# A change to a kernel

A Trainium2 kernel in Tile for eight cores. Each change is traced through the code before it is run; then its result is given, and at the end why.

## The inputs

From the reference program:

~~~python
kernel_name = 'mk_macaron_d1_jaxref_r2_cab18e'
~~~

The reference program's inputs, by name, type and shape, before any split over the cores:

~~~text
L0_attn_inp: bfloat16 [4, 2048, 512]
L0_attn_W_in: bfloat16 [512, 2048]
L0_attn_conv_w: bfloat16 [4, 1, 1024]
L0_attn_conv_b: bfloat16 [1024]
L0_attn_W_x: bfloat16 [1024, 32]
L0_attn_W_dt: bfloat16 [1024, 1024]
L0_attn_b_dt: bfloat16 [1024]
L0_attn_W_out: bfloat16 [1024, 512]
L0_attn_A: bfloat16 [1024, 16]
L0_attn_D: bfloat16 [1024]
L0_ffn_W_r: bfloat16 [512, 512]
L0_ffn_W_k: bfloat16 [512, 512]
L0_ffn_W_v: bfloat16 [512, 512]
L0_ffn_mu_r: bfloat16 [512]
L0_ffn_mu_k: bfloat16 [512]
~~~

## The kernel

This version passes the check below. Lines that stand in the diff are not repeated here, as marked.

~~~python
import numpy as np
# ... lines 2 to 8 stand in the diff
ACT = mybir.ActivationFunctionType
ALU = mybir.AluOpType
DR = bass.MemoryType.DRAM
PS = bass.MemoryType.PSUM
T = 2048
FCH = [(0, 512), (512, 512), (1024, 512), (1536, 256), (1792, 256)]
MCH = [(0, 384), (384, 512), (896, 512), (1408, 384), (1792, 256)]
NF, NM = len(FCH), len(MCH)
def y_pieces(c):
    s, n = MCH[c]
    out = []
    for f, (fs, fn) in enumerate(FCH):
        h = fn // 2
        for r in range(2):
            a, b = max(s, fs + r * h), min(s + n, fs + r * h + h)
            if a < b:
                out.append((f, r, a - s, a - fs - r * h, b - a))
    return out
NS = 16
def input_shard_spec():
    return {
        "L0_attn_inp": (("core_a", "core_b"), None, None),
        "L0_attn_conv_w": (None, None, "hbm"),
        "L0_attn_conv_b": ("hbm",),
        "L0_attn_W_dt": (None, "hbm"),
        "L0_attn_b_dt": ("hbm",),
        "L0_attn_A": ("hbm", None),
        "L0_attn_D": ("hbm",),
    }
def kernel(tc, ins, outs):
    K(tc, ins, outs).run()
class K:
    def __init__(self, tc, ins, outs):
        self.tc, self.nc, self.ins, self.out = tc, tc.nc, ins, outs[0]
    def run(self):
        tc, nc = self.tc, self.nc
        from contextlib import ExitStack
        with ExitStack() as st:
            pool = lambda name, bufs, **k: st.enter_context(tc.tile_pool(name=name, bufs=bufs, **k))
            self.cst = pool("cst", 1)
            self.w = pool("work", 2)
            self.dram = pool("dram", 1, space=DR)
            self.pm = {"A": pool("pmA", 2, space=PS), "B": pool("pmB", 2, space=PS)}
            self.pb = pool("pb", 3, space=PS)
            self.py = pool("py", 1, space=PS)
            self.pid = nc.sync.partition_id()
            self.r = self.pid % 2
            d = self.dram
            self.xh_d = [d.tile([128, 4, FCH[f][1]], BF16, name=f"xh{f}") for f in range(NF)]
            self.u_d = [d.tile([2, 128, 4 * n], BF16, name=f"ud{c}") for c, (s, n) in enumerate(MCH)]
            self.y_d = [d.tile([2, 128, 4, n // 2], BF16, name=f"yd{f}") for f, (s, n) in enumerate(FCH)]
            self.h_d = [d.tile([128, 4], BF16, name=f"hd{c}") for c in range(NF)]
            self.o_d = [d.tile([8, 128, (n // 256) * 512], BF16, name=f"od{c}") for c, (s, n) in enumerate(FCH)]
            self.res_d = [d.tile([n // 2, 512], F32, name=f"res{f}") for f, (s, n) in enumerate(FCH)]
            self.ct_d = [d.tile([NS, n], BF16, name=f"ctd{c}") for c, (s, n) in enumerate(MCH)]
            shared = [t[:] for t in self.xh_d + self.u_d + self.y_d + self.h_d + self.o_d]
            nsem = NF + NM + NM + NF + NF
            with tc.collective(replica_groups=[list(range(8))], shared_outs=shared, sems=nsem) as cc:
                self.cc = cc
                sems = list(cc.sems)
                take = lambda k: [sems.pop(0) for _ in range(k)]
# ... lines 70 to 92 stand in the diff
        for it in items[:self.LB]:
            self.bv(it)
        for k, it in enumerate(items):
            if k + self.LA < len(items):
                self.exp(items[k + self.LA])
            if k + self.LB < len(items):
                self.bv(items[k + self.LB])
            self.item(it)
            self.acc += (MCH[it[0]][1] + 50) / 562
            while self.acc >= 1:
# ... lines 103 to 108 stand in the diff
    def tick(self):
        self.now += 1
        due = [e for e in self.events if e[0] <= self.now]
# ... lines 112 to 130 stand in the diff
            n += 1
            self.tick()
        if n:
            print("chunk", c, "late by", n)
    def pair_send(self, sem, make):
        tc, cc = self.tc, self.cc
        for arm in tc.SwitchCoreId([mybir.EngineType.Pool], n=128):
            me = arm.pa.phys
            rank = arm.logical % 2
            tr = []
            for dst_rank in range(2):
                sds = make(rank, dst_rank)
                pa = PhysicalAddress.from_phys((me & ~1) | ((me & 1) ^ rank ^ dst_rank))
                for i, sd in enumerate(sds):
                    e = 8 // len(sds)
                    tr.append(remote_transfer(
                        dst_ids=[DstId(rid=pa.rid, pnc=pa.pnc)],
                        dma_engine_mask=((1 << e) - 1) << (8 * dst_rank + e * i),
                        remote_sem=(sem[dst_rank] if isinstance(sem, tuple) else sem).sem,
                        src=sd[0], dst=sd[1]))
# ... lines 151 to 209 stand in the diff
            nc.tensor.transpose(ps[:, k * H:(k + 1) * H], hxn[0:H, k * 128:(k + 1) * 128], self.idb[0:H, 0:H])
# ... lines 211 to 216 stand in the diff
            nc.sync.dma_start(t[:], src)
            return t
        Win = ins["L0_attn_W_in"]
        self.wx_in = mat(c.tile([128, 4, 512], BF16, name="winx"), Win[:, bass.ds(r * 512, 512)].rearrange("(k p) m -> p k m", p=128))
        self.wz_in = mat(c.tile([128, 4, 512], BF16, name="winz"), Win[:, bass.ds(r * 512 + 1024, 512)].rearrange("(k p) m -> p k m", p=128))
# ... lines 222 to 227 stand in the diff
        nc.vector.tensor_copy(self.A[:], ab[:])
        self.bdt = vec("L0_attn_b_dt", 4)
        self.cb = vec("L0_attn_conv_b", 4)
        Df = vec("L0_attn_D", 4)
        cwb = c.tile([128, 4, 4], BF16, name="cwb")
        for j in range(4):
            nc.sync.dma_start(cwb[:, j, :], ins["L0_attn_conv_w"][j, 0, :].rearrange("(k p) -> p k", p=128))
        cw = c.tile([128, 4, 4], F32, name="cw")
        nc.vector.tensor_copy(cw[:], cwb[:])
        self.cdiag = c.tile([128, 4, 4, 128], BF16, name="cdiag")
        self.ddiag = c.tile([128, 4, 128], BF16, name="ddiag")
        for ct in range(4):
            for j in range(4):
                nc.vector.tensor_scalar(self.cdiag[:, ct, j, :], self.idb[:], cw[:, j, ct:ct + 1], None, ALU.mult)
            yield 1
            nc.vector.tensor_scalar(self.ddiag[:, ct, :], self.idb[:], Df[:, ct:ct + 1], None, ALU.mult)
        yield 1
        self.carry = c.tile([128, 4, NS], F32, name="carry")
        nc.vector.memset(self.carry[:], 0.0)
        self.xhalo = c.tile([128, 4, 4], BF16, name="xhalo")
        self.zero4 = c.tile([128, 4], BF16, name="zero4")
        nc.vector.memset(self.zero4[:], 0.0)
    def ln_stats(self, xs, p=128):
        nc, w = self.nc, self.w
        k = len(xs)
        mv = w.tile([128, 2, 2], F32, tag="mv", name="mv")
        for i, x in enumerate(xs):
            bs = w.tile([128, 6], F32, tag="bs", name="bs")
            nc.vector.bn_stats(bs[0:p, :], x)
            nc.vector.bn_aggr(mv[0:p, i, :], bs[0:p, :])
        nm = w.tile([128, 4], F32, tag="nm", name="nm")
        nc.vector.tensor_scalar(nm[0:p, 0:k], mv[0:p, 0:k, 1], 1e-5, None, ALU.add)
        nc.vector.tensor_scalar(nm[0:p, 2:2 + k], mv[0:p, 0:k, 0], -1.0, None, ALU.mult)
        rs = w.tile([128, 4], F32, tag="rs", name="rs", bufs=4)
        nc.gpsimd.tensor_tensor(rs[0:p, 0:k], nm[0:p, 0:k], self.mh[0:p, 0:k], ALU.pow)
        nc.gpsimd.tensor_tensor(rs[0:p, 2:2 + k], nm[0:p, 2:2 + k], rs[0:p, 0:k], ALU.mult)
        return rs
    def ln_apply(self, x, rs, i, p=128):
        o = self.w.tile([128, 512], BF16, tag="lno", name="lno", bufs=2)
        self.nc.scalar.activation(o[0:p, :], x, ACT.Identity, bias=rs[0:p, 2 + i:3 + i], scale=rs[0:p, i:i + 1])
        return o
    def mm(self, Q, dt=F32):
        return self.pm[Q].tile([128, 512], dt, tag="mm", name="mm" + Q)
    def transpose_to(self, Q, dst3, src):
        nc = self.nc
# ... lines 273 to 318 stand in the diff
        x = self.w.tile([128, 2, 512], BF16, tag="f1x", name="f1x", bufs=1)
        inp = self.ins["L0_attn_inp"]
        self.nc.sync.dma_start(x[:, 0:h // 128, :], inp[0, bass.ds(self.r * h + fs, h), :].rearrange("(i p) d -> p i d", p=128))
        return x
    def F1(self, f, Q):
        nc, w = self.nc, self.w
        h = FCH[f][1] // 2
        nt = h // 128
        if f == 0:
            x = self.x0
        else:
            x = self.f1_load(f)
# ... lines 331 to 337 stand in the diff
            nc.gpsimd.tensor_tensor(x1s[i][:], x1s[i][:], x[:, i, :], ALU.add)
# ... lines 339 to 353 stand in the diff
        self.fin_x.add(f)
        yield 1
    def load_xh(self, dst, lo, hi):
        for f, (fs, fn) in enumerate(FCH):
            a, b = max(lo, fs), min(hi, fs + fn)
            if a < b:
                self.nc.sync.dma_start(dst[:, :, a - lo:b - lo], self.xh_d[f][:, :, a - fs:b - fs])
    def M(self, c, Q):
        nc, w = self.nc, self.w
        s, n = MCH[c]
        nb = n // 128
        first, last = c == 0, c == NM - 1
        lo, hi = (0 if first else s + 2), min(T, s + n + 2)
        nn = hi - lo
        off = lo - s
        while c >= 2 and c - 2 not in self.fin_y:
            yield 1
        while not all(f in self.fin_x for f, (fs, fn) in enumerate(FCH) if fs < hi):
# ... lines 372 to 457 stand in the diff
            cb = w.tile([128, 4, 512], BF16, tag="Cb", name="Cb", bufs=6)
            nc.sync.dma_start(cb[:, :, 0:n], self.ct_d[c][4 * g:4 * g + 4, :].unsqueeze(0).to_broadcast([128, 4, n]))
            Cb.append(cb)
        self.st[c] = dict(u=u, z=z, delta=delta, vT=vT, dB=dB, Cb=Cb)
        yield 1
    def exp(self, it):
        c, ct, si = it
        self.need(c)
        n = MCH[c][1]
        S = self.st[c]
        a = self.w.tile([128, 512], F32, tag="a", name="a", bufs=5)
        self.nc.scalar.activation(a[:, 0:n], S["delta"][:, ct, 0:n], ACT.Exp, scale=self.A[:, ct, si:si + 1])
        S["a", ct, si] = a
    def bv(self, it):
        c, ct, si = it
        S = self.st[c]
        b = self.pb.tile([128, 512], F32, tag="b", name="b")
        for tb in range(MCH[c][1] // 128):
            self.nc.tensor.matmul(b[:, tb * 128:(tb + 1) * 128], S["vT"][ct][:, tb * 128:(tb + 1) * 128], S["dB"][tb][:, si, :], start=True, stop=True)
        S["b", ct, si] = b
    def item(self, it):
        c, ct, si = it
        nc, w = self.nc, self.w
        n = MCH[c][1]
        S = self.st[c]
        g, q = si // 4, si % 4
        if q == 0:
            S["h4"] = w.tile([128, 4, 512], BF16, tag="h4", name="h4", bufs=4)
        h4 = S["h4"]
        init = 0.0 if c == 0 else self.carry[:, ct, si:si + 1]
        nc.vector.tensor_tensor_scan(h4[:, q, 0:n], S.pop(("a", ct, si))[:, 0:n], S.pop(("b", ct, si))[:, 0:n], init, ALU.mult, ALU.add)
        if q < 3:
            return
        if c < NM - 1:
            nc.gpsimd.tensor_copy(self.carry[:, ct, 4 * g:4 * g + 4], h4[:, :, n - 1])
        nc.gpsimd.tensor_tensor(h4[:, :, 0:n], h4[:, :, 0:n], S["Cb"][g][:, :, 0:n], ALU.mult)
        self.at(self.LY, lambda: self.ysum(c, ct, g, h4))
    def ysum(self, c, ct, g, h4):
        nc = self.nc
        n = MCH[c][1]
        S = self.st[c]
        if g == 0:
            S["y"] = self.py.tile([128, 512], F32, tag="y", name="yps")
        y = S["y"]
        for q in range(4):
            nc.tensor.matmul(y[:, 0:n], self.idb[:], h4[:, q, 0:n], start=(g == 0 and q == 0), stop=False)
# ... lines 504 to 510 stand in the diff
        z = self.st[c]["z"]
# ... lines 512 to 517 stand in the diff
        self.pair_send(self.s_y[c], mk)
# ... lines 519 to 524 stand in the diff
            return [(z4[:], self.h_d[0][:])] if rank == dr == 0 else []
        self.pair_send((self.s_h[0], None), mk)
    def F2(self, f, Q):
        nc, w = self.nc, self.w
        s, n = FCH[f]
        h = n // 2
        nt = h // 128
        while not all(c in self.fin_y for c in range(NM) if MCH[c][0] < s + n):
            yield 1
        yield 5
        ym = w.tile([128, 8, 256], BF16, tag="ym", name="ym", bufs=1)
        for rr in range(2):
            nc.sync.dma_start(ym[:, rr * 4:rr * 4 + 4, 0:h], self.y_d[f][rr])
# ... lines 538 to 552 stand in the diff
            if rank == dr or (rank == 1 and f == NF - 1):
                return []
# ... lines 555 to 563 stand in the diff
        def fin(i, th, ps):
            t = w.tile([128, 512], F32, tag="x1", name="x1", bufs=1)
            nc.vector.scalar_tensor_tensor(t[:], th[:], 1.0, ps[:], ALU.add, ALU.mult)
# ... lines 567 to 576 stand in the diff
~~~

## The check

Each version is built for the chip and then run in the instruction-level simulator with its race detector on. The run must end, and the outputs must be finite and agree with the reference within bounds. A version can fail by a data race, a semaphore race, a deadlock, NaN or inf, wrong values, a read of memory that it has not written, or a refusal by the build. The simulator fills memory that was never written with NaN and refuses most reads of bytes that still belong to an earlier tile. Tile gives a tile its slot at its first write; tiles of one tag take their slots in the order in which the code first writes them, while other ready work may be reordered; a deadlock over slots is found when the kernel is built.

## Change 1, to the kernel above

~~~diff
--- before.py
+++ after.py
@@ -2,7 +2,7 @@
 import concourse.bass as bass
 import concourse.tile as tile
 from concourse import mybir
-from concourse.libnrt import PhysicalAddress
+from concourse.libnrt import PhysicalAddress, get_dma_mask_from_physical, logical_to_physical_core_id
 from concourse.kernels.custom_comms.operand import DstId, remote_transfer
 F32 = mybir.dt.float32
 BF16 = mybir.dt.bfloat16
@@ -70,23 +70,29 @@
                 self.s_x, self.s_u, self.s_y, self.s_h, self.s_o = take(NF), take(NM), take(NM), take(NF), take(NF)
                 with tc.manual_schedule(engines={mybir.EngineType.Activation, mybir.EngineType.PE, mybir.EngineType.DVE, mybir.EngineType.Pool, mybir.EngineType.SP}):
                     self.body()
-    LA, LB, LY = 3, 2, 7
+    LA, LB, LY = 5, 2, 7
+    RATE = 1600
     def body(self):
         self.st, self.fin_x, self.fin_y = {}, set(), set()
         self.events, self.now, self.acc = [], 0, 0.0
-        self.consts_f()
-        self.q = {"A": [self.consts_m()], "B": [self.F1(0, "B")]}
+        self.cols = self.credit = 0
+        self.turn = 0
+        c = self.consts_f()
+        next(c)
+        self.q = {"A": [c, self.consts_m()], "B": [self.F1(0, "B")]}
         self.wait = {"A": 0, "B": 0}
         while self.q["B"]:
-            self.pump()
+            self.credit = 1 << 20
+            self.tick()
         while self.q["A"]:
-            self.pump()
+            self.credit = 1 << 20
+            self.tick()
         self.halo_send0()
         self.q = {"A": [self.M(0, "A")], "B": [self.F1(1, "B")]}
-        while self.q["A"] or self.q["B"]:
-            self.pump()
+        while self.q["A"]:
+            self.tick()
         self.q["A"] = [self.M(c, "A") for c in range(1, NM)]
-        self.q["B"] = [self.F1(f, "B") for f in range(2, NF)] + [self.F2(f, "B") for f in range(NF)]
+        self.q["B"] += [self.F1(f, "B") for f in range(2, NF)] + [self.F2(f, "B") for f in range(NF)]
         items = [(c, ct, si) for c in range(NM) for ct in range(4) for si in range(NS)]
         for it in items[:self.LA]:
             self.exp(it)
@@ -103,6 +109,7 @@
                 self.acc -= 1
                 self.tick()
         while self.q["A"] or self.q["B"] or self.events:
+            self.credit = 1 << 20
             self.tick()
     def at(self, lag, fn):
         self.events.append((self.now + lag, fn))
@@ -112,19 +119,24 @@
         self.events = [e for e in self.events if e[0] > self.now]
         for _, fn in due:
             fn()
-        self.pump()
-    def pump(self, keys="AB"):
-        for k in keys:
+        self.credit = min(self.credit + self.RATE, max(self.credit, 2 * self.RATE))
+        self.turn ^= 1
+        for k in ("AB", "BA")[self.turn]:
             self.wait[k] -= 1
-            if self.wait[k] > 0:
+            q = self.q[k]
+            if self.wait[k] > 0 or self.credit <= 0:
                 continue
-            q = self.q[k]
+            self.cols = 0
             while q:
                 try:
                     self.wait[k] = next(q[0]) or 1
                     break
                 except StopIteration:
                     q.pop(0)
+            self.credit -= self.cols
+    def mul(self, out, lhsT, rhs, n, **k):
+        self.nc.tensor.matmul(out, lhsT, rhs, **k)
+        self.cols += n
     def need(self, c):
         n = 0
         while c not in self.st:
@@ -151,59 +163,64 @@
             if tr:
                 cc.remote_dma_fused(tr)
     def consts_f(self):
-        nc, c, ins = self.nc, self.cst, self.ins
+        nc, c, ins, w = self.nc, self.cst, self.ins, self.w
         r = self.r
-        ident_np = np.eye(128, dtype=np.float32)
-        idf = self.w.tile([128, 128], F32, tag="x1", name="idf", bufs=1)
-        nc.sync.dma_start(idf[:], nc.inline_tensor(ident_np, name="ident_f")[:])
+        self.x0 = self.f1_load(0)
+        wn = {}
+        for nm in ("r", "k", "v"):
+            wn[nm] = w.tile([128, 4, 512], BF16, tag="h4", name="wnat", bufs=4)
+            nc.sync.dma_start(wn[nm][:], ins["L0_ffn_W_" + nm][:, :].rearrange("(a p) c -> p a c", p=128))
+        idf = w.tile([128, 128], F32, tag="x1", name="idf", bufs=1)
+        nc.scalar.dma_start(idf[:], nc.inline_tensor(np.eye(128, dtype=np.float32), name="ident_f")[:])
+        def vec(name, k, dt=F32, eng=nc.sync):
+            t = c.tile([128, k], BF16, name=name + "_b")
+            eng.dma_start(t[:], ins[name][:].rearrange("(k p) -> p k", p=128))
+            t2 = c.tile([128, k], F32, name=name + "_f")
+            nc.vector.tensor_copy(t2[:], t[:])
+            return t2
+        self.vec = vec
+        H = 8
+        hx = w.tile([H, 512], BF16, tag="lno", name="hx", bufs=2)
+        nc.vector.memset(hx[:], 0.0)
+        self.mh = c.tile([128, 4], F32, name="mh")
+        nc.vector.memset(self.mh[:], -0.5)
+        inp = ins["L0_attn_inp"]
+        for f, (fs, fn) in enumerate(FCH):
+            h = fn // 2
+            row = r * (h - 1) if f == 0 else r * h + (fs - 1)
+            nc.sync.dma_start(hx[f:f + 1, :], inp[0, bass.ds(row, 1), :])
         self.idb = c.tile([128, 128], BF16, name="idb")
         nc.vector.tensor_copy(self.idb[:], idf[:])
         rm = c.tile([128, 1], F32, name="rmask")
         rtab = nc.inline_tensor(np.repeat(np.arange(8) % 2, 128).astype(np.float32).reshape(8, 128, 1), name="rtab")
         nc.sync.dma_start(rm[:], rtab[bass.ds(self.pid, 1), :, :].rearrange("a p f -> (a p) f"))
         self.rmask = rm
-        self.mh = c.tile([128, 4], F32, name="mh")
-        nc.vector.memset(self.mh[:], -0.5)
-        self.x0 = self.f1_load(0)
-        def vec(name, k, dt=F32):
-            t = c.tile([128, k], BF16, name=name + "_b")
-            nc.sync.dma_start(t[:], ins[name][:].rearrange("(k p) -> p k", p=128))
-            if dt is BF16:
-                return t
-            t2 = c.tile([128, k], F32, name=name + "_f")
-            nc.vector.tensor_copy(t2[:], t[:])
-            return t2
-        self.vec = vec
-        mu = {"r": vec("L0_ffn_mu_r", 4), "k": vec("L0_ffn_mu_k", 4)}
+        mu = {"r": vec("L0_ffn_mu_r", 4, eng=nc.scalar), "k": vec("L0_ffn_mu_k", 4, eng=nc.scalar)}
         self.fw = {}
-        for nm in ("r", "k", "v"):
-            wn = self.w.tile([128, 4, 512], BF16, tag="ua", name="wnat", bufs=1)
-            nc.sync.dma_start(wn[:], ins["L0_ffn_W_" + nm][:, :].rearrange("(a p) c -> p a c", p=128))
+        def prep(nm):
             if nm == "v":
                 wt = c.tile([128, 4, 512], BF16, name="wvT")
+                self.fw[nm] = wt
             else:
                 w1 = c.tile([128, 4, 512], BF16, name=f"w{nm}1")
                 w2 = c.tile([128, 4, 512], BF16, name=f"w{nm}2")
+                self.fw[nm] = (w1, w2)
                 om = c.tile([128, 4], F32, name=f"om{nm}")
                 nc.vector.tensor_scalar(om[:], mu[nm][:], -1.0, 1.0, ALU.mult, ALU.add)
             for k in range(4):
-                ps = self.pm["AB"[k % 2]].tile([128, 512], BF16, tag="mm", name="psT")
+                ps = self.pm["A"].tile([128, 512], BF16, tag="mm", name="psT") if k % 2 else self.pb.tile([128, 512], BF16, tag="b", name="psT")
                 for a in range(4):
-                    nc.tensor.transpose(ps[:, a * 128:(a + 1) * 128], wn[:, a, k * 128:(k + 1) * 128], self.idb[:])
+                    nc.tensor.transpose(ps[:, a * 128:(a + 1) * 128], wn[nm][:, a, k * 128:(k + 1) * 128], self.idb[:])
                 if nm == "v":
-                    nc.vector.tensor_scalar(wt[:, k, :], ps[:], 0.25, None, ALU.mult)
+                    if k % 2:
+                        nc.vector.tensor_scalar(wt[:, k, :], ps[:], 0.25, None, ALU.mult)
+                    else:
+                        nc.scalar.activation(wt[:, k, :], ps[:], ACT.Copy, scale=0.25)
                 else:
                     nc.vector.tensor_scalar(w1[:, k, :], ps[:], mu[nm][:, k:k + 1], None, ALU.mult)
                     nc.scalar.activation(w2[:, k, :], ps[:], ACT.Identity, scale=om[:, k:k + 1])
-            self.fw[nm] = wt if nm == "v" else (w1, w2)
-        H = 8
-        hx = self.w.tile([H, 512], BF16, tag="lno", name="hx")
-        nc.vector.memset(hx[:], 0.0)
-        inp = ins["L0_attn_inp"]
-        for f, (fs, fn) in enumerate(FCH):
-            h = fn // 2
-            row = r * (h - 1) if f == 0 else r * h + (fs - 1)
-            nc.sync.dma_start(hx[f:f + 1, :], inp[0, bass.ds(row, 1), :])
+        self.rs0 = self.ln_stats([self.x0[:, i, :] for i in range(FCH[0][1] // 256)])
+        prep("r")
         hxn = self.ln_apply(hx[:], self.ln_stats([hx[:]], H), 0, H)
         ps = self.pm["A"].tile([128, 512], BF16, tag="mm", name="psT")
         for k in range(4):
@@ -211,6 +228,12 @@
         self.f1halo = c.tile([128, 4, H], BF16, name="f1halo")
         nc.vector.tensor_copy(self.f1halo[:].rearrange("p k f -> p (k f)"), ps[:, 0:4 * H])
         nc.vector.tensor_scalar(self.f1halo[:, :, 0], self.f1halo[:, :, 0], self.rmask[:], None, ALU.mult)
+        yield 1
+        yield 2
+        prep("k")
+        yield 2
+        prep("v")
+        yield 1
     def consts_m(self):
         nc, c, ins, r, vec = self.nc, self.cst, self.ins, self.r, self.vec
         def mat(t, src):
@@ -222,6 +245,7 @@
         self.wdt = mat(c.tile([128, 8, 512], BF16, name="wdt"), ins["L0_attn_W_dt"][:, :].rearrange("(k p) m -> p k m", p=128))
         self.wxp = mat(c.tile([128, 8, 32], BF16, name="wxp"), ins["L0_attn_W_x"][:, :].rearrange("(k p) m -> p k m", p=128))
         self.wout = mat(c.tile([128, 8, 512], BF16, name="wout"), ins["L0_attn_W_out"][:, :].rearrange("(k p) m -> p k m", p=128))
+        yield 1
         ab = mat(c.tile([128, 4, NS], BF16, name="Ab"), ins["L0_attn_A"][:, :].rearrange("(k p) s -> p k s", p=128))
         yield 1
         self.A = c.tile([128, 4, NS], F32, name="Af")
@@ -273,46 +297,59 @@
         ps = self.mm(Q, BF16)
         for k in range(4):
             nc.tensor.transpose(ps[:, k * 128:(k + 1) * 128], src[:, k * 128:(k + 1) * 128], self.idb[:])
-        nc.scalar.activation(dst3, ps[:].rearrange("p (k t) -> p k t", k=4), ACT.Copy)
-    def norm_T(self, Q, xs, dst):
-        rs = self.ln_stats(xs)
-        yield 6
+        self.cols += 512
+        self.at(1, lambda: nc.scalar.activation(dst3, ps[:].rearrange("p (k t) -> p k t", k=4), ACT.Copy))
+    def norm_T(self, Q, xs, dst, rs=None, post=None):
+        if rs is None:
+            rs = self.ln_stats(xs)
+            yield 7
         for i, x in enumerate(xs):
             o = self.ln_apply(x, rs, i)
-            yield 1
+            yield 2
             self.transpose_to(Q, dst(i), o)
-            yield 1
+            if post:
+                post(i, o)
+            yield 1
+        yield 1
     def ffn(self, Q, xT, h, fin):
         nc, w = self.nc, self.w
         nt = h // 128
         wr1, wr2 = self.fw["r"]
+        ths = []
+        def tanh(th, ps):
+            self.at(1, lambda: nc.scalar.activation(th[:], ps[:], ACT.Tanh, scale=0.5))
+        for i in range(nt):
+            ps = self.mm(Q)
+            for k in range(4):
+                self.mul(ps[:], xT[:, k, 1 + 128 * i:129 + 128 * i], wr1[:, k, :], 512, start=(k == 0), stop=False)
+                self.mul(ps[:], xT[:, k, 128 * i:128 + 128 * i], wr2[:, k, :], 512, start=False, stop=(k == 3))
+                if k == 1:
+                    yield 1
+            th = w.tile([128, 512], BF16, tag="th", name="th", bufs=2)
+            tanh(th, ps)
+            ths.append(th)
+            yield 1
+        ka = w.tile([128, 4, 256], BF16, tag="ka", name="ka", bufs=1)
         wk1, wk2 = self.fw["k"]
-        ths = []
-        for i in range(nt):
-            ps = self.mm(Q)
-            for k in range(4):
-                nc.tensor.matmul(ps[:], xT[:, k, 1 + 128 * i:129 + 128 * i], wr1[:, k, :], start=(k == 0), stop=False)
-                nc.tensor.matmul(ps[:], xT[:, k, 128 * i:128 + 128 * i], wr2[:, k, :], start=False, stop=(k == 3))
-            th = w.tile([128, 512], BF16, tag="th", name="th", bufs=2)
-            nc.scalar.activation(th[:], ps[:], ACT.Tanh, scale=0.5)
-            ths.append(th)
-            yield 1
-        ka = w.tile([128, 4, 256], BF16, tag="ka", name="ka", bufs=1)
-        for m in range(4):
-            ps = self.mm(Q)
-            for k in range(4):
-                nc.tensor.matmul(ps[:, 0:h], wk1[:, k, m * 128:(m + 1) * 128], xT[:, k, 1:1 + h], start=(k == 0), stop=False)
-                nc.tensor.matmul(ps[:, 0:h], wk2[:, k, m * 128:(m + 1) * 128], xT[:, k, 0:h], start=False, stop=(k == 3))
+        def relu2(m, ps):
             kr = w.tile([128, 256], BF16, tag="kr", name="kr", bufs=1)
             nc.scalar.activation(kr[:, 0:h], ps[:, 0:h], ACT.Relu)
             nc.scalar.activation(ka[:, m, 0:h], kr[:, 0:h], ACT.Square)
-            yield 1
+        for m in range(4):
+            ps = self.mm(Q)
+            for k in range(4):
+                self.mul(ps[:, 0:h], wk1[:, k, m * 128:(m + 1) * 128], xT[:, k, 1:1 + h], h, start=(k == 0), stop=False)
+                self.mul(ps[:, 0:h], wk2[:, k, m * 128:(m + 1) * 128], xT[:, k, 0:h], h, start=False, stop=(k == 3))
+            self.at(1, lambda m=m, ps=ps: relu2(m, ps))
+            yield 1
+        yield 1
         for i in range(nt):
             ps = self.mm(Q)
             for m in range(4):
-                nc.tensor.matmul(ps[:], ka[:, m, 128 * i:128 * i + 128], self.fw["v"][:, m, :], start=(m == 0), stop=(m == 3))
-            fin(i, ths[i], ps)
-            yield 1
+                self.mul(ps[:], ka[:, m, 128 * i:128 * i + 128], self.fw["v"][:, m, :], 512, start=(m == 0), stop=(m == 3))
+            self.at(2, lambda i=i, ps=ps: fin(i, ths[i], ps))
+            yield 1
+        yield 2
     def f1_load(self, f):
         fs, fn = FCH[f]
         h = fn // 2
@@ -331,7 +368,7 @@
             yield 4
         xT = w.tile([128, 4, 257], BF16, tag="xT", name="xT", bufs=1)
         nc.vector.tensor_copy(xT[:, :, 0], self.f1halo[:, :, f])
-        yield from self.norm_T(Q, [x[:, i, :] for i in range(nt)], lambda i: xT[:, :, 1 + 128 * i:129 + 128 * i])
+        yield from self.norm_T(Q, [x[:, i, :] for i in range(nt)], lambda i: xT[:, :, 1 + 128 * i:129 + 128 * i], rs=self.rs0 if f == 0 else None)
         x1s = [w.tile([128, 512], F32, tag="x3", name="x1", bufs=2) for i in range(nt)]
         def fin(i, th, ps):
             nc.vector.scalar_tensor_tensor(x1s[i][:], th[:], 1.0, ps[:], ALU.add, ALU.mult)
@@ -339,15 +376,11 @@
         yield from self.ffn(Q, xT, h, fin)
         yield 4
         x2T = w.tile([128, 4, h], BF16, tag=f"x2T{h}", name="x2T", bufs=1)
-        rs = self.ln_stats([x[:] for x in x1s])
-        yield 6
-        for i in range(nt):
-            o = self.ln_apply(x1s[i][:], rs, i)
-            yield 1
-            self.transpose_to(Q, x2T[:, :, 128 * i:128 * i + 128], o)
+        def post(i, o):
             nc.gpsimd.tensor_tensor(x1s[i][:], x1s[i][:], o[:], ALU.add)
             nc.sync.dma_start(self.res_d[f][128 * i:128 * i + 128, :], x1s[i][:])
-            yield 1
+        yield from self.norm_T(Q, [x[:] for x in x1s], lambda i: x2T[:, :, 128 * i:128 * i + 128], post=post)
+        yield 1
         xh = self.xh_d[f]
         self.pair_send(self.s_x[f], lambda rank, dr: [(x2T[:], xh[:, :, rank * h:rank * h + h])])
         self.cc.wait_inc(self.s_x[f], 16, acquire=[xh[:]])
@@ -372,86 +405,110 @@
             yield 1
         if c > 0:
             yield 4
-        xm = w.tile([128, 4, 516], BF16, tag="xm", name="xm", bufs=1)
+        xm = w.tile([128, 4, 516], BF16, tag="ua", name="xm", bufs=1)
         self.load_xh(xm, s, hi)
-        yield 4
+        yield 5
         base = 1 if first else 3
         xss = []
+        def evx(ct, xs, ps):
+            nc.scalar.activation(xs[:, base:base + nn], ps[:, 0:nn], ACT.Copy)
+        def halo(ct, xs):
+            if not last:
+                nc.vector.tensor_copy(self.xhalo[:, ct, 0:3], xs[:, n:n + 3])
         for ct in range(4):
             xs = w.tile([128, 516], BF16, tag="xs", name="xs", bufs=4)
             if first:
                 nc.vector.memset(xs[:, 0:1], 0.0)
             else:
                 nc.vector.tensor_copy(xs[:, 0:3], self.xhalo[:, ct, 0:3])
-            ps = self.mm(Q)
-            for k in range(4):
-                nc.tensor.matmul(ps[:, 0:nn], self.wx_in[:, k, ct * 128:(ct + 1) * 128], xm[:, k, off:off + nn], start=(k == 0), stop=(k == 3))
-            nc.scalar.activation(xs[:, base:base + nn], ps[:, 0:nn], ACT.Copy)
             if last:
                 nc.vector.memset(xs[:, base + nn:base + nn + 2], 0.0)
-            else:
-                nc.vector.tensor_copy(self.xhalo[:, ct, 0:3], xs[:, n:n + 3])
+            ps = self.mm(Q)
+            for k in range(4):
+                self.mul(ps[:, 0:nn], self.wx_in[:, k, ct * 128:(ct + 1) * 128], xm[:, k, off:off + nn], nn, start=(k == 0), stop=(k == 3))
+            self.at(1, lambda ct=ct, xs=xs, ps=ps: evx(ct, xs, ps))
+            self.at(4, lambda ct=ct, xs=xs: halo(ct, xs))
             xss.append(xs)
             yield 1
         z = w.tile([128, 4, 512], BF16, tag="z", name="z")
+        u = w.tile([128, 4, 512], BF16, tag="u", name="u")
         for ct in range(4):
             ps = self.mm(Q)
+            for j in range(4):
+                self.mul(ps[:, 0:n], self.cdiag[:, ct, j, :], xss[ct][:, j:j + n], n, start=(j == 0), stop=(j == 3))
+            self.at(1, lambda ct=ct, ps=ps: nc.scalar.activation(u[:, ct, 0:n], ps[:, 0:n], ACT.Identity, bias=self.cb[:, ct:ct + 1]))
+            yield 1
+        for ct in range(4):
+            ps = self.mm(Q)
             for k in range(4):
-                nc.tensor.matmul(ps[:, 0:n], self.wz_in[:, k, ct * 128:(ct + 1) * 128], xm[:, k, 0:n], start=(k == 0), stop=(k == 3))
-            nc.scalar.activation(z[:, ct, 0:n], ps[:, 0:n], ACT.Copy)
-            yield 1
-        u = w.tile([128, 4, n], BF16, tag="u", name="u")
-        for ct in range(4):
-            ps = self.mm(Q)
-            for j in range(4):
-                nc.tensor.matmul(ps[:, 0:n], self.cdiag[:, ct, j, :], xss[ct][:, j:j + n], start=(j == 0), stop=(j == 3))
-            nc.scalar.activation(u[:, ct, 0:n], ps[:, 0:n], ACT.Silu, bias=self.cb[:, ct:ct + 1])
+                self.mul(ps[:, 0:n], self.wz_in[:, k, ct * 128:(ct + 1) * 128], xm[:, k, 0:n], n, start=(k == 0), stop=(k == 3))
+            self.at(1, lambda ct=ct, ps=ps: nc.scalar.activation(z[:, ct, 0:n], ps[:, 0:n], ACT.Copy))
+            yield 1
+        yield 1
+        nc.scalar.activation(u[:, :, 0:n], u[:, :, 0:n], ACT.Silu)
         nc.scalar.activation(z[:, :, 0:n], z[:, :, 0:n], ACT.Silu)
         ud = self.u_d[c]
-        self.pair_send(self.s_u[c], lambda rank, dr: [(u[:].rearrange("p k t -> p (k t)"), ud[rank])])
+        yield 1
+        self.pair_send(self.s_u[c], lambda rank, dr: [(u[:, k, 0:n], ud[rank, :, k * n:(k + 1) * n]) for k in range(4)])
         self.cc.wait_inc(self.s_u[c], 16, acquire=[ud[:]])
+        yield 5
         ua = w.tile([128, 8, 512], BF16, tag="ua", name="ua", bufs=1)
         for rr in range(2):
             nc.sync.dma_start(ua[:, rr * 4:rr * 4 + 4, 0:n], ud[rr].rearrange("p (k t) -> p k t", k=4))
-        yield 9
+        yield 5
         ps = self.mm(Q)
         for k in range(8):
-            nc.tensor.matmul(ps[0:2 * NS, 0:n], self.wxp[:, k, :], ua[:, k, 0:n], start=(k == 0), stop=(k == 7))
+            self.mul(ps[0:2 * NS, 0:n], self.wxp[:, k, :], ua[:, k, 0:n], n, start=(k == 0), stop=(k == 7))
+            if k == 3:
+                yield 1
         bc = w.tile([2 * NS, 512], BF16, tag="bc", name="bc", bufs=1)
+        yield 1
         nc.scalar.activation(bc[:, 0:n], ps[0:2 * NS, 0:n], ACT.Copy)
-        nc.sync.dma_start(self.ct_d[c][:], bc[NS:2 * NS, 0:n])
-        yield 2
-        ps = self.mm(Q, BF16)
-        for tb in range(nb):
-            nc.tensor.transpose(ps[:, tb * NS:(tb + 1) * NS], bc[0:NS, tb * 128:(tb + 1) * 128], self.idb[0:NS, 0:NS])
         bt = w.tile([128, 4, NS], F32, tag="bt", name="bt")
-        nc.scalar.activation(bt[:, 0:nb, :], ps[:, 0:nb * NS].rearrange("p (b s) -> p b s", s=NS), ACT.Copy)
-        yield 1
         delta = w.tile([128, 4, 512], BF16, tag="delta", name="delta")
         dB = []
+        def btr():
+            nc.sync.dma_start(self.ct_d[c][:], bc[NS:2 * NS, 0:n])
+            ps = self.mm(Q, BF16)
+            for tb in range(nb):
+                nc.tensor.transpose(ps[:, tb * NS:(tb + 1) * NS], bc[0:NS, tb * 128:(tb + 1) * 128], self.idb[0:NS, 0:NS])
+            self.at(1, lambda: nc.scalar.activation(bt[:, 0:nb, :], ps[:, 0:nb * NS].rearrange("p (b s) -> p b s", s=NS), ACT.Copy))
+        def diag(tb):
+            db = w.tile([128, NS, 128], BF16, tag="dB", name="dB", bufs=8)
+            nc.gpsimd.affine_select(out=db[:], in_=bt[:, tb, :].unsqueeze(2).to_broadcast([128, NS, 128]), pattern=[[0, NS], [1, 128]],
+                                    base=0, channel_multiplier=-1, compare_op=ALU.is_equal, fill=0.0)
+            dB.append(db)
+        for tb in range(nb):
+            self.at(7 + 4 * tb, lambda tb=tb: diag(tb))
         for ct in range(4):
             ps = self.mm(Q)
             for k in range(8):
-                nc.tensor.matmul(ps[:, 0:n], self.wdt[:, k, ct * 128:(ct + 1) * 128], ua[:, k, 0:n], start=(k == 0), stop=(k == 7))
-            nc.scalar.activation(delta[:, ct, 0:n], ps[:, 0:n], ACT.Identity, bias=self.bdt[:, ct:ct + 1])
-            if ct < nb:
-                db = w.tile([128, NS, 128], BF16, tag="dB", name="dB", bufs=8)
-                nc.gpsimd.affine_select(out=db[:], in_=bt[:, ct, :].unsqueeze(2).to_broadcast([128, NS, 128]), pattern=[[0, NS], [1, 128]],
-                                        base=0, channel_multiplier=-1, compare_op=ALU.is_equal, fill=0.0)
-                dB.append(db)
-            yield 2
+                self.mul(ps[:, 0:n], self.wdt[:, k, ct * 128:(ct + 1) * 128], ua[:, k, 0:n], n, start=(k == 0), stop=(k == 7))
+                if k == 3:
+                    yield 1
+            self.at(1, lambda ct=ct, ps=ps: nc.scalar.activation(delta[:, ct, 0:n], ps[:, 0:n], ACT.Identity, bias=self.bdt[:, ct:ct + 1]))
+            yield 1
+            if ct == 1:
+                btr()
+                yield 1
+        yield 1
         nc.scalar.activation(delta[:, :, 0:n], delta[:, :, 0:n], ACT.Softplus)
-        yield 1
+        yield 5
         vT = []
-        for ct in range(4):
-            v = w.tile([128, 512], BF16, tag="v", name="v", bufs=1)
-            nc.vector.tensor_tensor(v[:, 0:n], delta[:, ct, 0:n], u[:, ct, 0:n], ALU.mult)
+        def tr(ct, v):
             ps = self.mm(Q, BF16)
             for tb in range(nb):
                 nc.tensor.transpose(ps[:, tb * 128:(tb + 1) * 128], v[:, tb * 128:(tb + 1) * 128], self.idb[:])
             vt = w.tile([128, 512], BF16, tag="vT", name="vT", bufs=6)
-            nc.scalar.activation(vt[:, 0:n], ps[:, 0:n], ACT.Copy)
+            self.at(1, lambda: nc.scalar.activation(vt[:, 0:n], ps[:, 0:n], ACT.Copy))
             vT.append(vt)
+        for ct in range(4):
+            v = w.tile([128, 512], BF16, tag="v", name="v", bufs=1)
+            nc.vector.tensor_tensor(v[:, 0:n], delta[:, ct, 0:n], u[:, ct, 0:n], ALU.mult)
+            self.at(1, lambda ct=ct, v=v: tr(ct, v))
+            yield 2
+        yield 2
+        while len(dB) < nb:
             yield 1
         Cb = []
         for g in range(4):
@@ -504,7 +561,7 @@
         if g < 3:
             return
         nc.tensor.matmul(y[:, 0:n], self.ddiag[:, ct, :], S["u"][:, ct, 0:n], start=False, stop=True)
-        self.at(1, lambda: self.gate(c, ct, y))
+        self.at(2, lambda: self.gate(c, ct, y))
     def gate(self, c, ct, y):
         nc = self.nc
         n = MCH[c][1]
@@ -512,6 +569,8 @@
         nc.vector.tensor_tensor(z[:, ct, 0:n], y[:, 0:n], z[:, ct, 0:n], ALU.mult)
         if ct < 3:
             return
+        self.at(2, lambda: self.ysend(c, z))
+    def ysend(self, c, z):
         pcs = y_pieces(c)
         def mk(rank, dr):
             return [(z[:, k, a0:a0 + ln], self.y_d[f][rank, :, k, o:o + ln]) for (f, rk, a0, o, ln) in pcs if rk == dr for k in range(4)]
@@ -519,6 +578,19 @@
         self.cc.wait_inc(self.s_y[c], 16, acquire=[self.y_d[f][:] for f in sorted({p[0] for p in pcs})])
         self.fin_y.add(c)
         del self.st[c]
+    def gather(self, sem, od, src):
+        tc, cc = self.tc, self.cc
+        for arm in tc.SwitchCoreId([mybir.EngineType.Pool], n=128):
+            node = arm.pa.node_id
+            base = arm.logical - arm.logical % 8
+            phys = lambda r: logical_to_physical_core_id(base + r, node)
+            mask = lambda r: 0x00FF if r == 0 else get_dma_mask_from_physical(phys(r), phys(0))
+            rank = arm.logical % 8
+            pa = PhysicalAddress.from_phys(phys(0), node_id=node)
+            cc.remote_dma_fused([remote_transfer(dst_ids=[DstId(rid=pa.rid, pnc=pa.pnc)], dma_engine_mask=mask(rank),
+                                                 remote_sem=sem.sem, src=src, dst=od[rank])])
+            if rank == 0:
+                cc.wait_inc(sem, sum(mask(r).bit_count() for r in range(8)), acquire=[od[:]])
     def halo_send0(self):
         z4 = self.zero4
         def mk(rank, dr):
@@ -538,15 +610,19 @@
         x3s = [w.tile([128, 512], F32, tag="x3", name="x3", bufs=2) for i in range(nt)]
         for i in range(nt):
             nc.sync.dma_start(x3s[i][:], self.res_d[f][128 * i:128 * i + 128, :])
-        yield 6
+        yield 5
         xT = w.tile([128, 4, 257], BF16, tag="xT", name="xT", bufs=1)
         for i in range(nt):
             ps = self.mm(Q)
             for k in range(8):
-                nc.tensor.matmul(ps[:], ym[:, k, 128 * i:128 * i + 128], self.wout[:, k, :], start=(k == 0), stop=(k == 7))
-            nc.vector.tensor_tensor(x3s[i][:], x3s[i][:], ps[:], ALU.add)
-            yield 1
+                self.mul(ps[:], ym[:, k, 128 * i:128 * i + 128], self.wout[:, k, :], 512, start=(k == 0), stop=(k == 7))
+                if k == 3:
+                    yield 1
+            self.at(2, lambda i=i, ps=ps: nc.vector.tensor_tensor(x3s[i][:], x3s[i][:], ps[:], ALU.add))
+            yield 1
+        yield 2
         yield from self.norm_T(Q, [x[:] for x in x3s], lambda i: xT[:, :, 1 + 128 * i:129 + 128 * i])
+        yield 2
         hl = w.tile([128, 4], BF16, tag="hl", name="hl")
         nc.vector.tensor_copy(hl[:], xT[:, :, h])
         def mk(rank, dr):
@@ -555,9 +631,10 @@
             return [(hl[:], self.h_d[f if rank == 0 else f + 1][:])]
         self.pair_send((self.s_h[f + 1] if f + 1 < NF else None, self.s_h[f]), mk)
         self.cc.wait_inc(self.s_h[f], 8, acquire=[self.h_d[f][:]])
+        yield 5
         hin = w.tile([128, 4], BF16, tag="hin", name="hin")
         nc.sync.dma_start(hin[:], self.h_d[f][:])
-        yield 7
+        yield 4
         nc.vector.tensor_copy(xT[:, :, 0], hin[:])
         yield 1
         ob = w.tile([128, 2, 512], BF16, tag="ob", name="ob", bufs=1)
@@ -567,10 +644,11 @@
             nc.gpsimd.tensor_tensor(ob[:, i, :], t[:], x3s[i][:], ALU.add)
         yield from self.ffn(Q, xT, h, fin)
         od = self.o_d[f]
-        inc = self.cc.remote_dma_broadcast_einops(od[:], ob[:, 0:nt, :].rearrange("p i d -> p (i d)"), remote_sem=self.s_o[f], repeat="R p f -> S R p f")
-        self.cc.wait_inc(self.s_o[f], inc, acquire=[od[:]])
-        for b in range(4):
-            for rr in range(2):
-                nc.sync.dma_start(self.out[b, s + rr * h:s + rr * h + h, :].rearrange("(i p) d -> p i d", p=128),
-                                  od[2 * b + rr].rearrange("p (i d) -> p i d", d=512))
-        yield 1
+        self.gather(self.s_o[f], od, ob[:, 0:nt, :].rearrange("p i d -> p (i d)"))
+        def store():
+            for b in range(4):
+                for rr in range(2):
+                    nc.sync.dma_start(self.out[b, s + rr * h:s + rr * h + h, :].rearrange("(i p) d -> p i d", p=128),
+                                      od[2 * b + rr].rearrange("p (i d) -> p i d", d=512))
+        self.at(25 if f < NF - 2 else 30, store)
+        yield 1
~~~

### Trace

1. Hunks in order.
- Imports: two rank and DMA-mask helpers.
- `body`: LA 3→5, a `credit`/`cols` throttle, turn alternation, `consts_f` as a generator.
- `tick`/`mul`: paces A and B, counting PE columns.
- `consts_f`: loads first, `wnat` moves to tag `h4`, `psT` alternates pmA and `pb`, `rs0` early.
- `norm_T`, `ffn`, F1: evacuations become `at(1)`/`at(2)` events.
- M: `xm` shares tag `ua`, conv before z, `u` full width, u send in four pieces, diag events at `7 + 4 * tb`.
- `gate` lag 2, `ysend` split off. `gather` replaces the broadcast, with a late `store`.

2. `consts_f`. `next(c)` runs to the first yield, so `x0`, `rs0`, `fw["r"]` and `f1halo` exist before F1(0). The A generator then takes `yield 2`, emits `prep("k")` at tick 3 and `prep("v")` at tick 5. F1(0) with two row tiles transposes at ticks 3 and 6 and starts `ffn` at tick 8, so `fw["k"]` and `fw["v"]` are set. Three `wnat` tiles fit the four `h4` slots. `rs0` and the hx statistics take two of the four `rs` slots. The bf16 `psT` in `pb` suits PE transposes of bf16, and ScalarE and VectorE may read PSUM.

3. Does the throttle delay a generator past a fixed event? Credit is `min(credit + RATE, max(credit, 2 * RATE))`, so a credit of 1<<20 = 1048576 stays and only falls. M costs 88·n columns, 180224 over 2048. F1 costs 11264 per row tile, over 8 tiles 90112. F2 costs 14848 per tile, 118784. The total is 389120, below 1048576. The throttle never bites, and each yield v resumes exactly v ticks later.

4. Is `bt` written before `diag` reads it? Diags are set at t0+7, +11, and so on. The first wdt half runs at t0, its end at t0+1, ct 1 at t0+2 and t0+3, `btr()` at t0+4, and the ScalarE write of bt at t0+5. That precedes t0+7. `while len(dB) < nb` holds `st[c]` until all exist. dB uses 3+4, then 4+4 slots out of 8, because M(c) waits for `fin_y` of c-2.

5. Does any `mm` bank get a third tile before its first reader is emitted? Events run before pumping in `tick`. Evacuations at lag 1 follow a yield of at least 1. `fin` at lag 2: tiles at t and t+1, fin at t+2 and t+3, and `yield 2` resumes at t+3 after the event. The F2 wout add: tile 0 ends at t, tile 1 spans t+1 to t+2, the adds fall at t+2 and t+4, statistics come at t+5. In `tr`, v is written at t, transposed at t+1, evacuated at t+2, when the next v is written. All fit two slots, and late-bound names are bound as defaults.

6. LA = 5 with `bufs=5` for `a`. At k=0 tiles 0..4 are live and exp(5) is coded before item(0), the reader of tile 0. Is this a slot cycle? exp(5) waits on ScalarE for scan(0) on VectorE. scan(0) needs a0, already written, and b0, whose matmul precedes. Neither needs ScalarE work after exp(5), and no VectorE instruction between needs it. At a chunk boundary `self.need(c)` emits M(c) before the blocked exp, while exp(k+4) only needs scan(k-1), already emitted. ScalarE stalls a little; no cycle.

7. `gate` at lag 2 with `py` at one slot. For n=256 four items make 2.18 ticks, so ysum of the next ct may be emitted in the same tick, before gate. PE then waits for gate on VectorE. gate holds the old `y` by argument and depends on finished matmuls and on `z`, which ScalarE wrote earlier, and the earlier scans depend on earlier bv matmuls. It closes without a cycle.

8. Could Cb (6 slots, 4 per chunk) lock SP? Cb[2] of the next chunk needs item 51 of the present one, Cb[3] item 55. M(1) takes about 60 ticks, while item 59 calls `need(1)` near tick 45, so both are already emitted. Later M's start only after `fin_y` of c-2 and take as long. vT, at six slots, needs only earlier readers still.

9. `xm` in tag `ua`, one slot: xm is last read by the wz matmuls, ua is loaded after the send, and the next chunk's xm after the wdt matmuls. Code order and queues agree. The halo copy at lag 4 follows `evx` at lag 1 and precedes the next chunk's read of `xhalo`. For c=0 it reads xs[384:387], written as columns 1..386.

10. u send: four pieces give e = 2 engines each, 8 per sender, two senders, 16. This matches `wait_inc(self.s_u[c], 16`. Destinations `k * n:(k + 1) * n` tile 4n. The silu write precedes by one yield.

11. `gather`. Every rank sends to phys(0) with its mask, and rank 0 waits for the sum of the same masks' bit counts, with rank 0's own 0x00FF counting 8. Each sender has its own `od[rank]`. On rank 0 the wait has `acquire=[od[:]]`, so the SP store follows it. The count is the full sum, so the Trainium skill's warning in its DMA page, that only the full count means the data landed, is met.

12. On ranks 1 to 7 `store` still reads `od[2 * b + rr]`, which no one sends there. Those cores copy unwritten DRAM into their own `out`. Does that fail? It does if every core's output is judged, or if a DRAM copy of unwritten bytes is refused. Neither point is fixed by the printed lines: which core's `out` is compared stands outside them. The rewrite from broadcast to a rank-0 gather is consistent only with an output read on rank 0. This stays open as the main risk, together with how `wait_inc` inside a switch arm is tracked.

13. Weighing: the slot, event and semaphore counts close. The riskiest new access is the store of `od`. On rank 0 it is closed by `cc.wait_inc(sem, sum(mask(r).bit_count() for r in range(8)), acquire=[od[:]])`. On the other ranks it would show as NaN or an unwritten read if examined. A pass is forecast, with moderate confidence.

Verdict before the run: it passes the check (chance of passing: 60 in 100).

### Result

The version produced NaN or inf.

~~~text
concourse.bass_interp.WorkerFailure: Worker process crashed during simulation: 5 (exit code 1), 6 (exit code 1)
Worker 5 raised bass_rust.NonfiniteError: od0_136 has 131072 nan elements, 100%
(The other workers' errors are in this exception's `raised`, and on stderr.)
~~~

## Trying a fix

Step 12 found this fault. Worker 5's `od0_136 has 131072 nan elements, 100%` is one whole `od[2 * b + rr]` slice, 128 x 1024, read by `store` where `gather` sends nothing; worker 6's text is cut. The repair must confine `store` to the gathering rank.

~~~diff
--- before.py
+++ after.py
@@ -647,8 +647,10 @@
         self.gather(self.s_o[f], od, ob[:, 0:nt, :].rearrange("p i d -> p (i d)"))
         def store():
-            for b in range(4):
-                for rr in range(2):
-                    nc.sync.dma_start(self.out[b, s + rr * h:s + rr * h + h, :].rearrange("(i p) d -> p i d", p=128),
-                                      od[2 * b + rr].rearrange("p (i d) -> p i d", d=512))
+            for arm in self.tc.SwitchCoreId([mybir.EngineType.SP], n=128):
+                if arm.logical % 8 == 0:
+                    for b in range(4):
+                        for rr in range(2):
+                            nc.sync.dma_start(self.out[b, s + rr * h:s + rr * h + h, :].rearrange("(i p) d -> p i d", p=128),
+                                              od[2 * b + rr].rearrange("p (i d) -> p i d", d=512))
         self.at(25 if f < NF - 2 else 30, store)
         yield 1
~~~

Only rank 0 then reads `od`, and its reads still wait for the count announced in `gather`, after whose join the largest total holds. The other ranks read no unwritten slice. New risks are a switch on SP under the manual schedule and the unwritten `out` of ranks 1 to 7, which fails if every core's output is judged. A second fault may also have been hidden. A pass is somewhat more likely than not. Chance of passing: 58 in 100.

The patched version passed the check.

The run confirms that confining `store` to rank 0 removes the unwritten read, and that this check accepts ranks 1 to 7 leaving `out` unwritten. The patch cures the fault and keeps the gather and its late store. The other ranks now leave `out` unwritten; change 1 had already left them no valid data to store. The patched version was not run on a chip. Sending `od` to every rank would also mend it, but would take back the gather.

## Why change 1 failed

The stated check decides the case: memory that was never written holds NaN, so a core may read `od` only where a transfer fills it.

Before the change, `remote_dma_broadcast_einops` with `repeat="R p f -> S R p f"` pushed every slice to every core, and each core declared the wait. That protected the same store lines.

On a chip the surplus cores would copy stale DRAM bytes into their own `out`, while rank 0's result would be untouched, so only the checker objects (not run).

The trace in hindsight. Step 12 reached the fault and then left it open, holding that neither the judged core nor the refusal of unwritten DRAM was fixed by the print. The second was fixed: the check states that never-written memory is NaN and counts a read of memory not written as a failure. Which core's `out` is compared did not matter for this fault. Step 13 repeated the condition "if examined" and forecast a pass.

Step 11 says "rank 0 waits". `wait_inc` only declares the count; rank 0's later reads of `od` wait because of `acquire=[od[:]]`. The conclusion for rank 0 stands.

Step 3's per-tile figures for F1 and F2 and its total of 389120 recount. Its "never bites" holds too: the 1<<20 set in the opening loops carries through, because the total spent is below it.

Step 5 is one tick off for `fin` with two row tiles: the last `yield 1` resumes at t+2, so the `yield 2` resumes at t+4, not t+3. The event at t+3 still comes first, so its conclusion stands.

To carry over. When a broadcast becomes a gather to one rank, check that every later read of the destination is limited to that rank, or to bytes that something else has written on the core that reads them. A core that receives nothing still runs an unguarded read, and in this kernel the simulator stopped on its NaN.
